# A change to a kernel

A Trainium2 kernel in Tile for eight cores. Each change is traced through the code before it is run; then its result is given, and at the end why.

## The inputs

From the reference program:

~~~python
kernel_name = 'mk_prb_d1_jaxref_r8_e028c8'
~~~

The reference program's inputs, by name, type and shape, before any split over the cores:

~~~text
L0_attn_x: bfloat16 [2, 1024, 128]
L0_attn_W: bfloat16 [128, 256]
L0_attn_b: bfloat16 [256]
L0_attn_gamma: bfloat16 [128]
L0_attn_beta: bfloat16 [128]
L0_ffn_g1: bfloat16 [128]
L0_ffn_g2: bfloat16 [128]
L0_ffn_w_down: bfloat16 [128, 64]
L0_ffn_wq: bfloat16 [64, 64]
L0_ffn_wk: bfloat16 [64, 64]
L0_ffn_wv: bfloat16 [64, 64]
L0_ffn_w_up: bfloat16 [64, 128]
L0_ffn_router_w: bfloat16 [128, 8]
L0_ffn_w1: bfloat16 [8, 128, 256]
L0_ffn_w2: bfloat16 [8, 256, 128]
L0_ffn_w3: bfloat16 [8, 128, 256]
~~~

## The kernel

This version passes the check below.

~~~python
import math
import numpy as np
import ml_dtypes
import concourse.bass as bass
from concourse import mybir
from concourse.replica_groups import get_dma_mask_from_physical
from concourse.libnrt import PhysicalAddress, logical_to_physical_core_id
DT = mybir.dt
ALU = mybir.AluOpType
ACTF = mybir.ActivationFunctionType
AX = mybir.AxisListType
F32, F32R, BF, FH = DT.float32, DT.float32r, DT.bfloat16, DT.float16
S, D, L, H, E, FF = 1024, 128, 64, 16, 8, 256
OFF = 68.0
NS = 32
BIG = 3.0e38
def input_shard_spec():
    return {"L0_attn_x": ("core_a", None, None)}
def _consts():
    bf = ml_dtypes.bfloat16
    p = np.arange(128)
    c0 = (1.0 + 1e-5) ** -0.5
    cen = (np.eye(128) - 1.0 / 128) * c0
    rowmask = (p[:, None] // 16 == np.arange(8)[None, :]).astype(np.float32)
    sel = np.zeros((128, 128), np.float32)
    for h in range(16):
        for e in range(2):
            for d in range(4):
                sel[4 * h + d, 8 * h + 4 * e + d] = 1
    pos = np.arange(S, dtype=np.float32)
    inv = (1.0 / np.float32(10000.0) ** (np.arange(0, 4, 2, dtype=np.float32) / np.float32(4))).astype(np.float32)
    ang = (pos[:, None] * inv[None, :]).astype(np.float32).astype(np.float64)
    co, si = np.cos(ang), np.sin(ang)
    tab = np.stack([co[:, 0], co[:, 0], co[:, 1], co[:, 1], -si[:, 0], si[:, 0], -si[:, 1], si[:, 1]], -1)
    tabk = tab.reshape(8, 128, 8).transpose(1, 0, 2).reshape(128, 64)
    par = (p[:, None] // 16 % 2 == np.arange(2)[None, :]).astype(np.float32)
    f32c = np.concatenate([cen, rowmask, tabk, np.eye(128), par], 1).astype(np.float32)
    hfc = np.eye(128).astype(np.float16).view(bf)
    bfc = np.concatenate([np.eye(128).astype(bf), sel.astype(bf), hfc], 1)
    jf, jb = [], []
    k = np.arange(128)
    i32 = np.arange(32)
    for j in range(4):
        own = tab.reshape(256, 4, 8)[:, j].reshape(2, 128, 8).transpose(1, 0, 2).reshape(128, 16) * 0.5
        m01 = np.where(k[:, None] <= 4 * i32[None, :] + j, BIG, 0.0)
        jf.append(np.concatenate([own, m01, m01 / BIG], 1))
        smask = np.where(np.arange(512)[None, :] <= 4 * p[:, None] + j, 0.0, -1e30)
        jb.append(smask)
    return f32c, bfc, np.stack(jf).astype(np.float32), np.stack(jb).astype(bf)
def kernel(tc, ins, outs):
    nc = tc.nc
    Pool, PE, DVE, ACT = mybir.EngineType.Pool, mybir.EngineType.PE, mybir.EngineType.DVE, mybir.EngineType.Activation
    V, A, G, T, Y = nc.vector, nc.scalar, nc.gpsimd, nc.tensor, nc.sync
    f32c_n, bfc_n, jf_n, jb_n = _consts()
    f32c_d = nc.inline_tensor(f32c_n, name="c_f32")
    bfc_d = nc.inline_tensor(bfc_n, name="c_bf")
    jf_d = nc.inline_tensor(jf_n, name="c_jf")
    jb_d = nc.inline_tensor(jb_n, name="c_jb")
    x = ins["L0_attn_x"]
    out = outs[0]
    g = lambda n: ins["L0_ffn_" + n]
    a_ = lambda n: ins["L0_attn_" + n]
    with tc.sbuf_pool(name="sb", bufs=1) as sb, tc.sbuf_pool(name="pp", bufs=5) as pp, \
            tc.psum_pool(name="ps", bufs=2) as ps:
        def st(shape, dt=F32, name=None):
            return sb.tile(shape, dt, name=name)
        def psS(dt=F32):
            return ps.tile([128, 1024 if dt == F32 else 2048], dt, name="psS" + str(dt), tag="S")
        def psM(dt=F32):
            return ps.tile([128, 512 if dt == F32 else 1024], dt, name="psM" + str(dt), tag="M")
        ev = [st([128, 2, 4, 128], BF, "ev%d" % u) for u in range(2)]
        mine = [st([128, 128], BF, "mine%d" % u) for u in range(2)]
        xt = st([128, 8, 128], BF, "xt")
        xo = st([128, 2, 128], BF, "xo")
        cen = st([128, 128], F32, "cen")
        fc = st([128, 202], F32, "fc")
        bc = st([128, 384], BF, "bc")
        jf = st([128, 80], F32, "jf")
        jb = st([128, 512], BF, "jb")
        wd = st([128, 64], BF, "wd")
        g1 = st([128, 1], BF, "g1")
        g2 = st([128, 1], BF, "g2")
        wraw = st([64, 2, 64], BF, "wraw")
        wvr = st([64, 64], BF, "wvr")
        gw = st([128, 256], BF, "gw")
        bcol = st([128, 2], BF, "bcol")
        gam = st([128, 128], BF, "gam")
        bet = st([128, 128], BF, "bet")
        wup = st([64, 128], BF, "wup")
        rw = st([128, 8], BF, "rw")
        w1 = st([128, E, FF], BF, "w1")
        w3 = st([128, E, FF], BF, "w3")
        w2 = st([128, E, 2, 128], BF, "w2")
        xv = x[0].rearrange("(c p) d -> p c d", p=128)
        pid_g = G.partition_id()
        j_g = pid_g % 4
        G.dma_start(out=xo[:], in_=x[0].rearrange("(c p j) d -> p c j d", p=128, j=4)[:, :, bass.ds(j_g, 1), :].rearrange("p c o d -> p c (o d)"))
        G.dma_start(out=jf[:], in_=jf_d[bass.ds(j_g, 1)].rearrange("o p f -> p (o f)"))
        G.dma_start(out=jb[:], in_=jb_d[bass.ds(j_g, 1)].rearrange("o p f -> p (o f)"))
        warm = st([128, 512], BF, "warm")
        onesf = st([128, 1], F32, "onesf")
        dmy = st([128, 1], F32, "dmy")
        V.memset(onesf[:], 1.0)
        A.activation(dmy[:], onesf[:], ACTF.Exp)
        Y.dma_start(out=wd[:], in_=g("w_down")[:, :])
        Y.dma_start(out=cen[:], in_=f32c_d[:, 0:128])
        Y.dma_start(out=xt[:, 0:4, :], in_=xv[:, 0:4, :])
        Y.dma_start(out=wraw[:, 0, :], in_=g("wk")[:, :])
        Y.dma_start(out=wraw[:, 1, :], in_=g("wq")[:, :])
        Y.dma_start(out=wvr[:], in_=g("wv")[:, :])
        Y.dma_start(out=fc[:], in_=f32c_d[:, 128:330])
        A.dma_start(out=g1[:], in_=g("g1").rearrange("(p o) -> p o", o=1))
        A.dma_start(out=bc[:], in_=bfc_d[:, :])
        A.dma_start(out=xt[:, 4:8, :], in_=xv[:, 4:8, :])
        j_v = V.partition_id() % 4
        rmask = fc[:, 0:8]
        tabk = fc[:, 8:72].rearrange("p (c f) -> p c f", c=8)
        idf = fc[:, 72:200]
        pmask = fc[:, 200:202]
        hc = bc[:, 256:384].bitcast(FH)
        idb = bc[:, 0:128]
        sel = bc[0:64, 128:256]
        tabq = jf[:, 0:16].rearrange("p (c f) -> p c f", c=2)
        m01 = jf[:, 16:48]
        mk1 = jf[:, 48:80]
        vaug = st([128, 8, 16, 36], F32R, "vaug")
        kslot = st([128, 8, 16, 16], FH, "kslot")
        qslot = st([128, 2, 16, 16], FH, "qslot")
        mhalf = st([128, 10, 1], F32, "mhalf")
        def rsq(o_, i_, eps):
            n = i_.free_size()
            V.tensor_scalar(out=o_, in0=i_, scalar1=eps, scalar2=None, op0=ALU.add)
            G.tensor_tensor(out=o_, in0=o_, in1=mhalf[:, 0:n, :] if len(o_.shape) == 3 else mhalf[:, 0:n, 0], op=ALU.pow)
        st6 = st([128, 10, 6], F32, "st6")
        mv = st([128, 10, 2], F32, "mv")
        r2 = st([128, 10, 1], F32, "r2")
        rr = st([128, 10, 1], F32, "rr")
        xT = st([128, 10, 128], BF, "xT")
        src = lambda c: xo[:, c, :] if c < 2 else xt[:, c - 2, :]
        def stats(c0, c1):
            for c in range(c0, c1):
                V.bn_stats(out=st6[:, c, :], in_=src(c))
                V.bn_aggr(out=mv[:, c, :], in_=st6[:, c, :])
        def x_transpose(c0, c1, eng):
            pt = psM(BF)
            for c in range(c0, c1):
                T.transpose(pt[:, (c - c0) * 128:(c - c0 + 1) * 128], src(c), idb)
            o_, i_ = xT[:, c0:c1, :], pt[:, 0:128 * (c1 - c0)].rearrange("p (c t) -> p c t", t=128)
            (A.copy(o_, i_) if eng is A else V.tensor_copy(o_, i_))
        def pw2(c0, c1):
            rsq(r2[:, c0:c1], mv[:, c0:c1, 1:2], 1e-10 / (1 + 1e-5))
        wdf = st([128, 64], F32, "wdf")
        g1f = st([128, 1], F32, "g1f")
        wdh = st([64, 128], FH, "wdh")
        wdl = st([64, 128], FH, "wdl")
        whi = st([128, 5, 64], FH, "whi")
        wlo = st([128, 5, 64], FH, "wlo")
        def rope_mul(psk, pss, tb, n, nm):
            kA = st([128, n, 16, 4], F32, nm + "A")
            kB = st([128, n, 16, 4], F32, nm + "B")
            bcst = lambda ap: ap.unsqueeze(2).to_broadcast([128, n, 16, 4])
            V.tensor_tensor(out=kA[:], in0=psk, in1=bcst(tb[:, :, 0:4]), op=ALU.mult)
            V.tensor_tensor(out=kB[:], in0=pss, in1=bcst(tb[:, :, 4:8]), op=ALU.mult)
            return kA, kB
        def rope_add(ab):
            V.tensor_tensor(out=ab[0][:], in0=ab[0][:], in1=ab[1][:], op=ALU.add)
            return ab[0]
        tk = st([128, 8, 8], F32, "tk")
        tq = st([128, 2, 8], F32, "tq")
        KT = st([128, 2, 1024], FH, "KT")
        def kv_mm(c0, c1, alloc):
            pk = alloc()
            n = c1 - c0
            pkv = pk[:, 0:256 * n].rearrange("p (c f) -> p c f", c=n)
            for c in range(c0, c1):
                o_ = pkv[:, c - c0, 0:192].rearrange("p (s f) -> p s f", s=3)
                T.matmul(o_, lhsT=xT[:, 2 + c, :], rhs=whi[:, 0::2, :], start=True, stop=False)
                T.matmul(o_, lhsT=xT[:, 2 + c, :], rhs=wlo[:, 0::2, :], start=False, stop=True)
            return pkv[:, :, 0:192].rearrange("p c (s h d) -> p c s h d", s=3, h=16)
        def k_mul(pkv, c0, c1):
            n = c1 - c0
            V.tensor_tensor(out=tk[:, c0:c1], in0=tabk[:, c0:c1], in1=r2[:, 2 + c0:2 + c1].to_broadcast([128, n, 8]), op=ALU.mult)
            ab = rope_mul(pkv[:, :, 0], pkv[:, :, 1], tk[:, c0:c1, :], n, "k%d" % c0)
            return rope_add(ab), c0, c1
        def k_hi(kk, eng=None):
            rk, c0, c1 = kk
            n = c1 - c0
            ks_ = kslot[:, c0:c1].rearrange("p c h s -> p (c h) s")
            rk_ = rk[:].rearrange("p c h d -> p (c h) d")
            o_, i_ = ks_[:, :, 0:8].rearrange("p x (t d) -> p x t d", t=2), rk_.unsqueeze(2).to_broadcast([128, n * 16, 2, 4])
            A.copy(o_, i_) if eng is A else V.tensor_copy(o_, i_)
            return ks_, rk_
        def k_lo(kk):
            ks_, rk_ = kk
            V.tensor_tensor(out=ks_[:, :, 8:12], in0=rk_, in1=ks_[:, :, 0:4], op=ALU.subtract)
        def k_trans(c0, c1):
            n = c1 - c0
            pt = psM(FH)
            for gg in range(2):
                for u in range(n):
                    T.transpose(pt[:, (gg * n + u) * 128:(gg * n + u + 1) * 128],
                                kslot[:, c0 + u, 8 * gg:8 * gg + 8, :].rearrange("p h s -> p (h s)"), hc)
            return pt[:, 0:256 * n].rearrange("p (a t) -> p a t", a=2)
        def k_evac(pt, c0, c1):
            V.tensor_copy(KT[:, :, c0 * 128:c1 * 128], pt)
        def v_mul(pkv, c0, c1):
            n = c1 - c0
            rv = st([128, n, 16, 4], F32, "rv%d" % c0)
            V.tensor_tensor(out=rv[:], in0=pkv[:, :, 2], in1=r2[:, 2 + c0:2 + c1, :].unsqueeze(3).to_broadcast([128, n, 16, 4]), op=ALU.mult)
            return rv, c0, c1
        def v_put(vv):
            rv, c0, c1 = vv
            va = vaug[:, c0:c1].rearrange("p c h e -> p (c h) e")
            rv_ = rv[:].rearrange("p c h d -> p (c h) d")
            G.tensor_copy(va[:, :, 0:4], rv_)
            G.tensor_tensor(out=va[:, :, 4:8], in0=rv_, in1=va[:, :, 0:4].bitcast(F32), op=ALU.subtract)
        def q_mm(u):
            pq = psM()
            o_ = pq[:, 0:128].rearrange("p (s f) -> p s f", s=2)
            T.matmul(o_, lhsT=xT[:, u, :], rhs=whi[:, 1:4:2, :], start=True, stop=False)
            T.matmul(o_, lhsT=xT[:, u, :], rhs=wlo[:, 1:4:2, :], start=False, stop=True)
            return pq[:, 0:128].rearrange("p (c s h d) -> p c s h d", c=1, s=2, h=16)
        def q_mul(pqv, u):
            V.tensor_tensor(out=tq[:, u:u + 1], in0=tabq[:, u:u + 1], in1=r2[:, u:u + 1].to_broadcast([128, 1, 8]), op=ALU.mult)
            return rope_add(rope_mul(pqv[:, :, 0], pqv[:, :, 1], tq[:, u:u + 1], 1, "q%d" % u)), u
        def q_hi(qq, eng=None):
            rq, u = qq
            qs_ = qslot[:, u]
            rq_ = rq[:, 0]
            o_, i_ = qs_.rearrange("p x (t d) -> p x t d", d=4)[:, :, 0:3:2, :], rq_.unsqueeze(2).to_broadcast([128, 16, 2, 4])
            A.copy(o_, i_) if eng is A else V.tensor_copy(o_, i_)
            return qs_, rq_
        def q_lo(qq):
            qs_, rq_ = qq
            V.tensor_tensor(out=qs_[:, :, 4:8], in0=rq_, in1=qs_[:, :, 0:4], op=ALU.subtract)
        qT = st([128, 2, 2, 128], FH, "qT")
        def q_trans(u):
            pt = psM(FH)
            for gg in range(2):
                T.transpose(pt[:, gg * 128:(gg + 1) * 128], qslot[:, u, 8 * gg:8 * gg + 8, :].rearrange("p h s -> p (h s)"), hc)
            return pt[:, 0:256]
        def q_evac(u, pts, eng=None):
            o_ = qT[:, u].rearrange("p a b -> p (a b)")
            A.copy(o_, pts) if eng is A else V.tensor_copy(o_, pts)
        qm = [[st([128, 2, 128], FH, "qm%d%d" % (u, i)) for i in range(2)] for u in range(2)]
        qxt = st([128, 128], FH, "qxt")
        def q_mask(u, pts):
            V.tensor_scalar(out=qm[u][0][:].rearrange("p a t -> p (a t)"), in0=pts[0], scalar1=pmask[:, 0:1], scalar2=None, op0=ALU.mult)
            A.activation(qm[u][1][:].rearrange("p a t -> p (a t)"), pts[1], ACTF.Copy, scale=pmask[:, 1:2])
        ksd = st([128, 2, 8, NS], FH, "ksd")
        mxs = st([128, 2, 16], F32, "mxs")
        def sample_mm(u):
            p1 = psM()
            for gg in range(2):
                o_ = p1[:, gg * 8 * NS:(gg + 1) * 8 * NS]
                T.matmul(o_, lhsT=qT[:, u, gg, :], rhs=ksd[:, gg].rearrange("p h k -> p (h k)"), start=True, stop=(u == 1))
                if u == 0:
                    T.matmul(o_.rearrange("p (h k) -> p h k", h=8), lhsT=idb,
                             rhs=jb[:, 0:NS].unsqueeze(1).to_broadcast([128, 8, NS]), start=False, stop=True)
            return p1
        def sample_max(u, p1):
            V.tensor_reduce(out=mxs[:, u, :], in_=p1[:, 0:16 * NS].rearrange("p (h k) -> p h k", h=16), axis=AX.X, op=ALU.max)
            V.tensor_scalar(out=qslot[:, u, :, 12:13], in0=mxs[:, u, :].unsqueeze(2), scalar1=-1.0, scalar2=-OFF, op0=ALU.mult, op1=ALU.add)
        xn = st([128, 8, 128], BF, "xn")
        xnT = st([128, 1024], BF, "xnT")
        xnf = st([128, 8, 128], F32, "xnf")
        xno = st([128, 2, 128], F32, "xno")
        bh = st([128, 3], F32, "bh")
        th = st([128, 1024], F32, "th")
        gv = st([128, 1024], F32, "gv")
        tkk = st([128, 1024], F32, "tkk")
        ga = st([128, 1024], F32, "ga")
        gb = st([128, 1024], F32, "gb")
        hs = st([128, 1024], F32, "hs")
        ho = st([128, 256], F32, "ho")
        base = st([128, 2, 128], F32, "base")
        yy = st([128, 2, 128], F32, "yy")
        mvy = st([128, 2, 2], F32, "mvy")
        sty = st([128, 2, 6], F32, "sty")
        ry = st([128, 2, 1], F32, "ry")
        wup8 = st([128, 128], F32, "wup8")
        g2s = st([128, 1], F32, "g2s")
        wr = st([128, 8], F32, "wr")
        def xn_(c0, c1):
            n = c1 - c0
            bc_ = lambda ap: ap.to_broadcast([128, n, 128])
            G.tensor_tensor(out=xnf[:, c0:c1, :], in0=xt[:, c0:c1, :], in1=bc_(mv[:, 2 + c0:2 + c1, 0:1]), op=ALU.subtract)
            G.tensor_tensor(out=xn[:, c0:c1, :], in0=xnf[:, c0:c1, :], in1=bc_(rr[:, 2 + c0:2 + c1, :]), op=ALU.mult)
        def xn_trans(k):
            pt = psM(BF)
            for c in range(4):
                T.transpose(pt[:, c * 128:(c + 1) * 128], xn[:, 4 * k + c, :], idb)
            return pt
        def xn_evac(k, pt):
            V.tensor_copy(xnT[:, k * 512:(k + 1) * 512], pt[:, 0:512])
        def proj(k, w):
            p_ = ps.tile([128, 512], F32, name="ph", tag="O") if w == 0 else psM()
            T.matmul(p_[:], lhsT=gw[:, w * 128:(w + 1) * 128], rhs=xnT[:, k * 512:(k + 1) * 512], start=True, stop=True)
            return p_
        def gate_h(k, ph):
            sl_ = slice(k * 512, (k + 1) * 512)
            A.activation(th[:, sl_], ph[:], ACTF.Tanh, scale=0.5, bias=bh[:, 0:1])
            G.tensor_scalar(out=th[:, sl_], in0=th[:, sl_], scalar1=0.5, scalar2=0.5, op0=ALU.mult, op1=ALU.add)
        def gate_k(k, pk_):
            sl_ = slice(k * 512, (k + 1) * 512)
            A.activation(tkk[:, sl_], pk_[:], ACTF.Tanh, scale=0.5, bias=bh[:, 1:2])
            G.tensor_scalar(out=ga[:, sl_], in0=tkk[:, sl_], scalar1=-0.5, scalar2=0.5, op0=ALU.mult, op1=ALU.add)
            if k == 1:
                G.tensor_scalar(out=tkk[:, sl_], in0=tkk[:, sl_], scalar1=-0.5, scalar2=-0.5, op0=ALU.mult, op1=ALU.add)
        def gval(k, ph):
            sl_ = slice(k * 512, (k + 1) * 512)
            V.scalar_tensor_tensor(out=gv[:, sl_], in0=ph[:], scalar=bh[:, 2:3], in1=th[:, sl_], op0=ALU.add, op1=ALU.max)
        def scan(i):
            sq = slice(i * 256, i * 256 + 256)
            if i < 2:
                V.scalar_tensor_tensor(out=gb[:, sq], in0=ga[:, sq], scalar=-1.0, in1=gv[:, sq], op0=ALU.add, op1=ALU.mult)
            else:
                G.tensor_tensor(out=gb[:, sq], in0=tkk[:, sq], in1=gv[:, sq], op=ALU.mult)
            V.tensor_tensor_scan(out=hs[:, sq], data0=ga[:, sq], data1=gb[:, sq],
                                 initial=0.0 if i == 0 else hs[:, sq.start - 1:sq.start], op0=ALU.mult, op1=ALU.add)
        def fill(pk1):
            kt1 = k_trans(1, 3)
            k_evac(kt1, 1, 3)
            xp = psM(BF)
            for c in range(6, 10):
                T.transpose(xp[:, (c - 6) * 128:(c - 5) * 128], src(c), idb)
            stats(5, 8)
            pw2(5, 7)
            yield
            V.tensor_copy(xT[:, 6:10, :], xp[:, 0:512].rearrange("p (c t) -> p c t", t=128))
            stats(8, 10)
            pw2(7, 10)
            rsq(rr[:], mv[:, :, 1:2], 1e-5)
            yield
            pk3 = kv_mm(3, 5, psM)
            yield
            k3 = k_mul(pk3, 3, 5)
            v3 = v_mul(pk3, 3, 5)
            k_lo(k_hi(k3))
            v_put(v3)
            pk5 = kv_mm(5, 7, psM)
            yield
            kt3 = k_trans(3, 5)
            k5 = k_mul(pk5, 5, 7)
            v5 = v_mul(pk5, 5, 7)
            v_put(v5)
            yield
            k_evac(kt3, 3, 5)
            k_lo(k_hi(k5))
            pk7 = kv_mm(7, 8, psM)
            xn_(0, 4)
            yield
            kt5 = k_trans(5, 7)
            k7 = k_mul(pk7, 7, 8)
            v7 = v_mul(pk7, 7, 8)
            v_put(v7)
            yield
            k_evac(kt5, 5, 7)
            k_lo(k_hi(k7))
            pq0 = q_mm(0)
            xn_(4, 8)
            yield
            kt7 = k_trans(7, 8)
            q0 = q_mul(pq0, 0)
            q_lo(q_hi(q0))
            yield
            k_evac(kt7, 7, 8)
            for c in range(2):
                V.tensor_scalar(out=xno[:, c, :], in0=xo[:, c, :], scalar1=mv[:, c, 0:1], scalar2=rr[:, c, :], op0=ALU.subtract, op1=ALU.mult)
            xp0 = xn_trans(0)
            yield
            qt0 = q_trans(0)
            xn_evac(0, xp0)
            yield
            q_evac(0, qt0)
            xp1 = xn_trans(1)
            ph = proj(0, 0)
            yield
            p1 = sample_mm(0)
            xn_evac(1, xp1)
            gate_h(0, ph)
            pk_ = proj(0, 1)
            yield
            sample_max(0, p1)
            gate_k(0, pk_)
            pw8 = psM()
            T.matmul(pw8[:, 0:128], lhsT=sel, rhs=wup[:], start=True, stop=True)
            yield
            V.tensor_copy(wup8[:], pw8[:, 0:128])
            qt0 = [q_trans(0), q_trans(0)]
            gval(0, ph)
            yield
            q_mask(0, qt0)
            ph = proj(1, 0)
            scan(0)
            yield
            gate_h(1, ph)
            pk_ = proj(1, 1)
            scan(1)
            yield
            gate_k(1, pk_)
            yield
            gval(1, ph)
            yield
            scan(2)
            yield
            scan(3)
            yield
            V.tensor_copy(ho[:].unsqueeze(2), hs[:].rearrange("p (i j) -> p i j", j=4)[:, :, bass.ds(j_v, 1)])
            pt = psM()
            for u in range(2):
                T.transpose(pt[:, u * 128:(u + 1) * 128], ho[:, u * 128:(u + 1) * 128], idf)
            yield
            V.tensor_tensor(out=yy[:], in0=xno[:], in1=pt[:, 0:256].rearrange("p (u d) -> p u d", u=2), op=ALU.subtract)
            for _ in range(12):
                yield
            for u in range(2):
                V.bn_stats(out=sty[:, u, :], in_=yy[:, u, :])
            for u in range(2):
                V.bn_aggr(out=mvy[:, u, :], in_=sty[:, u, :])
            rsq(ry[:], mvy[:, :, 1:2], 1e-6)
            for u in range(2):
                V.tensor_scalar(out=base[:, u, :], in0=yy[:, u, :], scalar1=mvy[:, u, 0:1], scalar2=ry[:, u, :], op0=ALU.subtract, op1=ALU.mult)
            G.tensor_tensor(out=base[:], in0=base[:], in1=gam[:].unsqueeze(1).to_broadcast([128, 2, 128]), op=ALU.mult)
            G.tensor_tensor(out=base[:], in0=base[:], in1=bet[:].unsqueeze(1).to_broadcast([128, 2, 128]), op=ALU.add)
            G.tensor_tensor(out=base[:], in0=base[:], in1=xo[:], op=ALU.add)
            yield
        def attention(us, fillers, started):
            todo = []
            for u in us:
                for b in range(4 * (u + 1)):
                    lo = max(0, 32 * b - 128 * u)
                    todo += [(u, b, lo, 128 - lo, c) for c in range(2)]
            N = len(todo)
            first = {u: min(t for t in range(N) if todo[t][0] == u) for u in us}
            last = {u: max(t for t in range(N) if todo[t][0] == u) for u in us}
            po, spt, Pt = {}, {}, {}
            def S_(t):
                u, b, lo, n, c = todo[t]
                spt[t] = s_ps = psS()
                for i in range(4):
                    for k in range(2):
                        gg, par = divmod(i, 2)
                        r0 = 32 * (2 * c + k)
                        T.matmul(s_ps[:, k * 512 + i * n:k * 512 + (i + 1) * n],
                                 lhsT=KT[r0:r0 + 32, gg, b * 128:(b + 1) * 128],
                                 rhs=qm[u][par][r0:r0 + 32, gg, lo:128], start=True, stop=True)
            def E_(t):
                u, b, lo, n, c = todo[t]
                Pt[t] = P = pp.tile([128, 2, 4, n], F32R, name="P", tag="P")
                A.activation(P[:].rearrange("p a h i -> p a (h i)"),
                             spt[t][:].rearrange("p (a c) -> p a c", a=2)[:, :, 0:4 * n], ACTF.Exp)
            def M_(t):
                u, b, lo, n, c = todo[t]
                if b >= 4 * u:
                    v = Pt[t][:, :, :, 0:32].rearrange("p a h i -> p (a h) i")
                    if True:
                        V.tensor_tensor(out=v, in0=v.bitcast(F32), in1=m01.unsqueeze(1).to_broadcast([128, 8, 32]), op=ALU.min)
                    else:
                        G.tensor_tensor(out=v, in0=v.bitcast(F32), in1=mk1.unsqueeze(1).to_broadcast([128, 8, 32]), op=ALU.mult)
            def PV_(t):
                u, b, lo, n, c = todo[t]
                if t == first[u]:
                    po[u] = ps.tile([36, 4, 128], F32, name="po%d" % u, tag="O")
                for k in range(2):
                    for i in range(4):
                        gg, par = divmod(i, 2)
                        h = 8 * gg + 2 * (2 * c + k) + par
                        gq, p_ = divmod(h, 4)
                        w0 = 36 * h - 9 * p_
                        T.matmul(po[u][:, gq, lo:128], lhsT=vaug[:, b].rearrange("p h e -> p (h e)")[:, w0:w0 + 36],
                                 rhs=Pt[t][:, k, i, :], start=(t == first[u] and k == 0 and i == 0), stop=(t == last[u] and k == 1 and i == 3), skip_group_check=True)
                if t == last[u]:
                    started(u, po[u])
            for t in range(N + 2):
                if t == 18:
                    yield
                if t < N:
                    S_(t)
                    E_(t)
                if 1 <= t <= N:
                    M_(t - 1)
                for f in fillers[1:]:
                    next(f, None)
                if t >= 2:
                    PV_(t - 2)
                for f in list(fillers):
                    next(f, None)
        xa = st([128, 2, 128], F32, "xa")
        xaT = st([128, 2, 128], F32, "xaT")
        ts = st([128, 2, 128], BF, "ts")
        tT = st([128, 2, 128], BF, "tT")
        ss = st([128, 2, 1], F32, "ss")
        r3 = st([128, 2, 1], F32, "r3")
        jnk = st([128, 2, 128], F32, "jnk")
        gate = st([128, 2, 8], F32, "gate")
        acc = st([128, 2, 2, 128], F32, "acc")
        lg = st([128, 2, 8], F32, "lg")
        m8 = st([128, 2, 8], F32, "m8")
        nb_ = st([128, 2, 1], F32, "nb")
        gs = st([128, 2, 2], F32, "gs")
        oT = st([36, 2, 4, 128], F32, "oT")
        rl = st([128, 2, 16, 1], F32, "rl")
        on = st([128, 2, 16, 8], F32, "on")
        onT = st([128, 2, 128], F32, "onT")
        okj = st([128, 16], F32, "okj")
        ones16 = st([128, 16], F32, "ones16")
        cnt = st([128, 2], F32, "cnt")
        oki = st([1, 2], DT.int32, "oki")
        def chain(u, po, check):
            A.copy(oT[:, u], po[:])
            yield
            pt = psM()
            for gq in range(4):
                T.transpose(pt[:, gq * 36:(gq + 1) * 36], oT[:, u, gq, :], idf[0:36, 0:36])
            yield
            ptv = pt[:, 0:144].rearrange("p (h e) -> p h e", h=16)
            V.reciprocal(rl[:, u], ptv[:, :, 8:9])
            V.tensor_tensor(out=on[:, u], in0=ptv[:, :, 0:8], in1=rl[:, u].to_broadcast([128, 16, 8]), op=ALU.mult)
            yield
            pt2 = psM()
            T.transpose(pt2[:, 0:128], on[:, u].rearrange("p h e -> p (h e)"), idf)
            yield
            V.tensor_copy(onT[:, u], pt2[:, 0:128])
            yield
            pu = psM()
            T.matmul(pu[:, 0:128], lhsT=onT[:, u], rhs=wup8[:], start=True, stop=True)
            yield
            V.tensor_tensor(out=xa[:, u, :], in0=xno[:, u, :], in1=pu[:, 0:128], op=ALU.add)
            V.scalar_tensor_tensor(out=jnk[:, u, :], in0=xa[:, u, :], scalar=1.0, in1=xa[:, u, :], op0=ALU.mult, op1=ALU.mult, accum_out=ss[:, u, :])
            rsq(r3[:, u, :], ss[:, u, :], 128e-5)
            yield
            pt = psM()
            T.transpose(pt[:, 0:128], xa[:, u, :], idf)
            yield
            A.copy(xaT[:, u, :], pt[:, 0:128])
            V.tensor_scalar(out=ts[:, u, :], in0=xa[:, u, :], scalar1=r3[:, u, :], scalar2=None, op0=ALU.mult)
            yield
            ptt = psM(BF)
            T.transpose(ptt[:, 0:128], ts[:, u, :], idb)
            pl = psM()
            T.matmul(pl[:, 0:8], lhsT=xaT[:, u, :], rhs=wr[:], start=True, stop=True)
            yield
            V.tensor_scalar(out=tT[:, u, :], in0=ptt[:, 0:128], scalar1=g2s[:], scalar2=None, op0=ALU.mult)
            V.tensor_copy(lg[:, u, :], pl[:, 0:8])
            V.max(out=m8[:, u, :], in_=lg[:, u, :])
            V.tensor_scalar(out=nb_[:, u, :], in0=m8[:, u, 0:1], scalar1=m8[:, u, 1:2], scalar2=r3[:, u, :], op0=ALU.subtract, op1=ALU.mult)
            if check:
                V.scalar_tensor_tensor(out=okj[:], in0=rl[:, u].rearrange("p h o -> p (h o)"), scalar=1e-32, in1=ones16[:], op0=ALU.is_gt, op1=ALU.mult, accum_out=cnt[:, u:u + 1])
            yield
            A.activation(nb_[:, u, :], nb_[:, u, :], ACTF.Tanh, scale=0.5)
            yield
            V.tensor_scalar(out=gs[:, u, 0:1], in0=nb_[:, u, :], scalar1=0.5, scalar2=0.5, op0=ALU.mult, op1=ALU.add)
            V.tensor_scalar(out=gs[:, u, 1:2], in0=nb_[:, u, :], scalar1=-0.5, scalar2=0.5, op0=ALU.mult, op1=ALU.add)
            V.tensor_scalar(out=gate[:, u, :], in0=lg[:, u, :], scalar1=m8[:, u, 0:1], scalar2=gs[:, u, 0:1], op0=ALU.is_equal, op1=ALU.mult)
            V.tensor_scalar(out=lg[:, u, :], in0=lg[:, u, :], scalar1=m8[:, u, 1:2], scalar2=gs[:, u, 1:2], op0=ALU.is_equal, op1=ALU.mult)
            V.tensor_tensor(out=gate[:, u, :], in0=gate[:, u, :], in1=lg[:, u, :], op=ALU.max)
            yield
        def moe(u, fillers):
            hid = {}
            def H_(i):
                ph2 = psS()
                phv = ph2[:].rearrange("p (e w f t) -> p e w f t", e=2, w=2, f=2)
                for q in range(2):
                    for wi, w in enumerate((w1, w3)):
                        for f in range(2):
                            T.matmul(phv[:, q, wi, f], lhsT=w[:, 2 * i + q, f * 128:(f + 1) * 128], rhs=tT[:, u, :], start=True, stop=True)
                pv = ph2[:].rearrange("p (e w c) -> p e w c", e=2, w=2)
                sl = pp.tile([128, 2, 256], BF, name="sl", tag="sl")
                A.activation(sl[:], pv[:, :, 0], ACTF.Silu)
                hid[i] = hd = pp.tile([128, 2, 2, 128], BF, name="hid", tag="hid")
                V.tensor_tensor(out=hd[:].rearrange("p e f t -> p e (f t)"), in0=sl[:], in1=pv[:, :, 1], op=ALU.mult)
            def Y_(i):
                py = ps.tile([128, 512], F32, name="py", tag="O")
                for q in range(2):
                    for f in range(2):
                        T.matmul(py[:, q * 128:(q + 1) * 128], lhsT=hid[i][:, q, f], rhs=w2[:, 2 * i + q, f, :], start=(f == 0), stop=(f == 1))
                for q in range(2):
                    e = 2 * i + q
                    a_q = acc[:, u, q, :]
                    prev = a_q if i else (xa, base)[q][:, u, :]
                    if q == 1 and i < 3:
                        gy = pp.tile([128, 128], F32, name="gy", tag="gy")
                        A.activation(gy[:], py[:, 128:256], ACTF.Copy, scale=gate[:, u, e:e + 1])
                        G.tensor_tensor(out=a_q, in0=gy[:], in1=prev, op=ALU.add)
                    else:
                        V.scalar_tensor_tensor(out=a_q, in0=py[:, q * 128:(q + 1) * 128], scalar=gate[:, u, e:e + 1],
                                               in1=prev, op0=ALU.mult, op1=ALU.add)
                if i == 3:
                    V.tensor_tensor(out=mine[u][:], in0=acc[:, u, 0, :], in1=acc[:, u, 1, :], op=ALU.add)
            for i in range(6):
                if i < 4:
                    H_(i)
                for f in fillers:
                    next(f, None)
                if i >= 2:
                    Y_(i - 2)
        with tc.manual_schedule(engines={PE, DVE, ACT, Pool}):
            V.memset(warm[:], 0.0)
            G.memset(ones16[:], 1.0)
            V.memset(vaug[:, 0:4, :, 9:36].bitcast(F32), 0.0)
            G.memset(mhalf[:], -0.5)
            G.memset(kslot[:, :, :, 12:16], 1.0)
            G.memset(qslot[:, :, :, 12:16], 0.0)
            pwm = ps.tile([128, 512], F32, name="pwm", tag="O")
            def heat(n):
                for k in range(n):
                    T.matmul(pwm[:], lhsT=warm[:, 0:128], rhs=warm[:], start=True, stop=True)
            heat(7)
            V.tensor_copy(g1f[:], g1[:])
            V.tensor_scalar(out=wdf[:], in0=wd[:], scalar1=g1f[:], scalar2=None, op0=ALU.mult)
            pw = psM()
            T.matmul(pw[0:64, 0:128], lhsT=wdf[:], rhs=cen[:], start=True, stop=True)
            A.copy(wdh[:], pw[0:64, 0:128])
            stats(2, 3)
            pw2(2, 3)
            x_transpose(2, 6, A)
            V.tensor_tensor(out=wdl[:], in0=pw[0:64, 0:128], in1=wdh[:], op=ALU.subtract)
            stats(0, 2)
            pw2(0, 2)
            stats(3, 5)
            pw = psM()
            pwv = pw[:, 0:320].rearrange("p (a f) -> p a f", a=5)
            swo = pwv[:, 2:4, :].rearrange("p m (a two) -> p m a two", two=2)
            swi = wraw[:].rearrange("p m (a two) -> p m a two", two=2)
            for i, w_ in enumerate((wdh, wdl)):
                T.matmul(pwv[:, 0:2, :], lhsT=w_[:], rhs=wraw[:], start=(i == 0), stop=False, skip_group_check=True)
                T.matmul(swo[:, :, :, 0], lhsT=w_[:], rhs=swi[:, :, :, 1], start=False, stop=False, skip_group_check=True)
                T.matmul(swo[:, :, :, 1], lhsT=w_[:], rhs=swi[:, :, :, 0], start=False, stop=False, skip_group_check=True)
                T.matmul(pwv[:, 4, :], lhsT=w_[:], rhs=wvr[:], start=False, stop=(i == 1), skip_group_check=True)
            A.copy(whi[:], pwv)
            x_transpose(0, 2, A)
            V.tensor_tensor(out=wlo[:], in0=pwv, in1=whi[:], op=ALU.subtract)
            pw2(3, 5)
            heat(2)
            pk0 = kv_mm(0, 1, psS)
            pq1 = q_mm(1)
            k0 = k_hi(k_mul(pk0, 0, 1), A)
            q1 = q_hi(q_mul(pq1, 1), A)
            pk1 = kv_mm(1, 3, psS)
            k_lo(k0)
            q_lo(q1)
            heat(3)
            kt0 = k_trans(0, 1)
            qt1 = q_trans(1)
            for gg in range(2):
                V.tensor_tensor(out=ksd[:, gg], in0=kt0[:, gg, 0:NS].unsqueeze(1).to_broadcast([128, 8, NS]),
                                in1=rmask.unsqueeze(2).to_broadcast([128, 8, NS]), op=ALU.mult)
            q_evac(1, qt1, A)
            A.copy(KT[:, :, 0:128], kt0)
            heat(1)
            p1 = sample_mm(1)
            heat(3)
            k1 = k_hi(k_mul(pk1, 1, 3), A)
            sample_max(1, p1)
            qt1 = [q_trans(1), q_trans(1)]
            heat(1)
            k_lo(k1)
            q_mask(1, qt1)
            v0 = v_mul(pk0, 0, 1)
            v1 = v_mul(pk1, 1, 3)
            V.tensor_copy(vaug[:, :, :, 8:9].rearrange("p c h o -> p (c h) o"), onesf[:].unsqueeze(2).to_broadcast([128, 128, 1]))
            v_put(v0)
            v_put(v1)
            G.memset(vaug[:, 4:8, :, 9:36].bitcast(F32), 0.0)
            Y.dma_start(out=gw[:], in_=a_("W")[:, :])
            Y.dma_start(out=bcol[:], in_=a_("b").rearrange("(a p) -> p a", a=2))
            Y.dma_start(out=wup[:], in_=g("w_up")[:, :])
            Y.dma_start(out=rw[:], in_=g("router_w")[:, :])
            Y.dma_start(out=g2[:], in_=g("g2").rearrange("(p o) -> p o", o=1))
            Y.dma_start(out=gam[:], in_=a_("gamma")[:].partition_broadcast(128))
            Y.dma_start(out=bet[:], in_=a_("beta")[:].partition_broadcast(128))
            Y.dma_start(out=w1[:], in_=g("w1").rearrange("e d f -> d e f"))
            Y.dma_start(out=w3[:], in_=g("w3").rearrange("e d f -> d e f"))
            Y.dma_start(out=w2[:], in_=g("w2").rearrange("e (a p) d -> p e a d", p=128))
            for u in range(2):
                G.memset(ev[u][:].rearrange("p b c d -> p (b c d)").bitcast(F32), 0.0)
            V.tensor_scalar(out=bh[:, 0:2], in0=bcol[:], scalar1=0.5, scalar2=None, op0=ALU.mult)
            V.tensor_scalar(out=bh[:, 2:3], in0=bcol[:, 0:1], scalar1=0.5, scalar2=None, op0=ALU.add)
            V.tensor_scalar(out=g2s[:], in0=g2[:], scalar1=math.sqrt(128.0), scalar2=None, op0=ALU.mult)
            V.tensor_scalar(out=wr[:], in0=rw[:], scalar1=g2s[:], scalar2=None, op0=ALU.mult)
            fl = fill(pk1)
            chs, active = {}, [fl]
            def started(u, po):
                chs[u] = chain(u, po, True)
                if u == 1:
                    active.append(chs[u])
            att = attention((1, 0), active, started)
            next(att)
        if True:
            for _ in att:
                pass
            ch0, ch1 = chs[0], chs[1]
            next(ch0)
            A.activation(dmy[0:36], oT[:, 0, 0, 0:1], ACTF.Silu)
            for _ in ch1:
                pass
            for _ in ch0:
                pass
            for _ in fl:
                pass
            def refine():
                for u in range(2):
                    for h in range(16):
                        gg, hh = divmod(h, 8)
                        V.tensor_scalar(out=qxt[:], in0=qm[u][h % 2][:, gg, :], scalar1=rmask[:, hh:hh + 1], scalar2=None, op0=ALU.mult)
                        p1 = psS()
                        for kc in range(u + 1):
                            o_ = p1[:, kc * 512:(kc + 1) * 512]
                            T.matmul(o_, lhsT=qxt[:], rhs=KT[:, gg, kc * 512:(kc + 1) * 512], start=True, stop=kc < u)
                            if kc == u:
                                T.matmul(o_, lhsT=idb, rhs=jb[:], start=False, stop=True)
                        V.tensor_reduce(out=mxs[:, u, h:h + 1], in_=p1[:, 0:512 * (u + 1)], axis=AX.X, op=ALU.max)
                    V.tensor_tensor(out=mxs[:, u, :], in0=qslot[:, u, :, 12], in1=mxs[:, u, :], op=ALU.subtract)
                    V.tensor_copy(qslot[:, u, :, 12:13], mxs[:, u, :].unsqueeze(2))
                    q_mask(u, [q_trans(u), q_trans(u)])
            moe(1, [])
            pf = psM()
            T.matmul(pf[0:1, 0:2], lhsT=onesf[:], rhs=cnt[:], start=True, stop=True)
            V.tensor_copy(oki[:, 0:1], pf[0:1, 0:1])
            V.tensor_tensor(out=oki[:, 1:2], in0=oki[:, 0:1], in1=pf[0:1, 1:2], op=ALU.add)
            moe(0, [])
            okv = nc.values_load(oki[0:1, 1:2], engines=[PE, DVE, ACT, Pool, mybir.EngineType.SP])
            with tc.If(okv != 4096, preferred_fallthrough_block=False):
                refine()
                for _ in attention((1, 0), [], lambda u, po: [0 for _ in chain(u, po, False)]):
                    pass
                for u in (1, 0):
                    moe(u, [])
            with tc.collective(replica_groups=[list(range(8))], shared_outs=[ev[0][:], ev[1][:]], sems=2) as cc:
                def gather(u):
                    recv = cc.sems[1 - u]
                    for arm in tc.SwitchCoreId([Pool], n=128):
                        r = arm.logical % 8
                        base_l = arm.logical - r
                        pa = lambda l: logical_to_physical_core_id(l, 0)
                        if r == 0:
                            rinc = sum(bin(get_dma_mask_from_physical(pa(base_l + q), pa(base_l))).count("1") for q in range(1, 8))
                            if u == 1:
                                cc.wait_entry_barrier(synchronizes=[])
                            cc.wait_inc(recv, rinc, acquire=[ev[u][:]])
                        else:
                            tgt = pa(base_l)
                            mask = get_dma_mask_from_physical(arm.pa.phys, tgt)
                            ta = PhysicalAddress.from_phys(tgt)
                            cc.remote_dma(ev[u][:, r // 4, r % 4, :], mine[u][:], remote_sem=recv, pid=ta.pnc, routing_id=ta.rid, dma_engine_mask=mask)
                gather(1)
                gather(0)
            ov = out.rearrange("b (c p j) d -> c p b j d", c=2, j=4)
            for u in (1, 0):
                (A, Y)[u].dma_start(out=ov[u, :, 0, 0], in_=mine[u][:])
            for u in (1, 0):
                Y.dma_start(out=ov[u, :, 1], in_=ev[u][:, 1])
                A.dma_start(out=ov[u, :, 0, 1:4], in_=ev[u][:, 0, 1:4])
~~~

## The check

Each version is built for the chip and then run in the instruction-level simulator with its race detector on. The run must end, and the outputs must be finite and agree with the reference within bounds. A version can fail by a data race, a semaphore race, a deadlock, NaN or inf, wrong values, a read of memory that it has not written, or a refusal by the build. The simulator fills memory that was never written with NaN and refuses most reads of bytes that still belong to an earlier tile. Tile gives a tile its slot at its first write; tiles of one tag take their slots in the order in which the code first writes them, while other ready work may be reordered; a deadlock over slots is found when the kernel is built.

## Change 1, to the kernel above

~~~diff
--- before.py
+++ after.py
@@ -129,7 +129,7 @@
         mhalf = st([128, 10, 1], F32, "mhalf")
         def rsq(o_, i_, eps):
             n = i_.free_size()
-            V.tensor_scalar(out=o_, in0=i_, scalar1=eps, scalar2=None, op0=ALU.add)
+            G.tensor_scalar(out=o_, in0=i_, scalar1=eps, scalar2=None, op0=ALU.add)
             G.tensor_tensor(out=o_, in0=o_, in1=mhalf[:, 0:n, :] if len(o_.shape) == 3 else mhalf[:, 0:n, 0], op=ALU.pow)
         st6 = st([128, 10, 6], F32, "st6")
         mv = st([128, 10, 2], F32, "mv")
@@ -572,6 +572,8 @@
                 V.tensor_tensor(out=hd[:].rearrange("p e f t -> p e (f t)"), in0=sl[:], in1=pv[:, :, 1], op=ALU.mult)
             def Y_(i):
                 py = ps.tile([128, 512], F32, name="py", tag="O")
+                for _ in range(2):
+                    T.matmul(py[:, 256:512], lhsT=warm[:, 0:128], rhs=warm[:, 0:256], start=False, stop=True, skip_group_check=True)
                 for q in range(2):
                     for f in range(2):
                         T.matmul(py[:, q * 128:(q + 1) * 128], lhsT=hid[i][:, q, f], rhs=w2[:, 2 * i + q, f, :], start=(f == 0), stop=(f == 1))
~~~

### Trace

1. Hunks.
   - Hunk 1: in `rsq`, the add of `eps` moves from `V.tensor_scalar` to `G.tensor_scalar`. Operands are `o_` (`r2`, `rr`, `r3`, `ry`) and `i_` (`mv`, `mvy`, `ss`).
   - Hunk 2: `Y_` gains two matmuls into `py[:, 256:512]`, with `warm[:, 0:128]` and `warm[:, 0:256]`, `start=False`, before the real ones. It touches PSUM tag "O" (two slots of one bank).

2. Hunk 1, legality. `mv`, `mvy`, `ss` and all the outputs come from `st`, so they are F32 in SBUF; no PSUM reaches the Pool engine. `G.tensor_scalar` with two immediates already runs in `gate_h`; here there is one immediate and `op1` is absent. The shapes `[128,n,1]` and `[128,1]` are unchanged. Legal.

3. Hunk 1, ordering. Can the Pool queue stall for ever inside `manual_schedule`? The old `pow` on Pool already waited on the DVE add, which followed `bn_aggr`. Now the Pool add waits on `bn_aggr` directly, at the same place in the Pool queue. The first call is `pw2(2, 3)` after `stats(2, 3)`, and `G.memset(mhalf[:], -0.5)` is earlier. The next Pool instruction reads `o_`, a tracked dependency whose semaphore Tile generates. In the chain, `ss` is written by `accum_out=ss[:, u, :]` just before. No new cycle, no missing writer.

4. Hunk 1, values. `eps` is 1e-10/(1+1e-5), 1e-5, 1e-6 or 128e-5, added in fp32 as before; `pow` with -0.5 was already on Pool. This closes.

5. Hunk 2, operands. `warm` is `[128,512]` BF, zeroed by `V.memset(warm[:], 0.0)`, in a bufs=1 pool with its own name and never rewritten. K=128, M=128 and N=256 fit columns 256..511 of the 2 KiB bank. Each product is exactly 0.

6. Hunk 2, slots. The first write of `py` is now the filler, which does not depend on `hid[i]`, so it can be ready early. Can that starve the tag? Earlier "O" tiles are `pwm`, both `ph` and both `po`; all are first written before any `py`. Each `py` is released by its own gate reads, which need only `hid` and `gate`, and `H_` uses tag "S". No slot cycle follows.

7. Hunk 2, the real sums. The matmul for q=0, f=0 has `start=True`; it clears the written bits of the bank and overwrites columns 0..127. q=1 does the same for 128..255 after q=0 is complete. The evacuations read `py[:, q * 128:(q + 1) * 128]` and `py[:, 128:256]` only. Columns 256..511 reach no output, so wrong values do not follow.

8. Hunk 2, what the filler itself reads. With `start=False`, does it overwrite or add? The Trainium skill (PSUM page) states that such a matmul adds where the written bit is set and overwrites where it is clear, and that the bits belong to physical PSUM, so they survive a change of tile. At the first `Y_(0)` of `moe(1)` the slot comes from a `po` or `ph`. `po` is `[36, 4, 128]`: its only `start=True` is at t == first, k=0, i=0, and later matmuls set the bits for gq 2 and 3, which are columns 256..511, over the quadrants of its 36 partitions. `ph` sets all 512 columns on all partitions. Nothing in the new `py` has cleared them.

9. So the first filler adds 0 to bytes last written by an earlier tile: old bytes are read in order to accumulate. On partitions 36..127, a slot that only ever held `po` could even hold NaN fill. The second filler adds again. The next trips differ: after Y_(0), q=1's `start=True` leaves the bits of 256..511 clear, so a later `py` in that slot overwrites. The fault therefore falls on the first use of each slot, at `Y_(0)` and `Y_(1)` of `moe(1)`, on every schedule.

10. Does `heat` excuse it? `heat` uses `start=True` into `pwm`, so it never reads. `po` and `pwv` begin with a `start=True` in their bank before any `start=False`. `skip_group_check=True` silences the group test but not the bits. No line clears the bank between slot handover and the filler.

11. Other places. A bank conflict on handover closes: Tile makes the filler wait for the earlier tile's readers (`A.copy(oT[:, u], po[:])`, `gval`), and the later reads of `py` wait for PE. The `If` branch reuses the same `Y_` with no other buffer.

12. Forecast. Hunk 1 is sound. The certain event is the filler's accumulate into a fresh `py` whose written bits are still set by `po` or `ph`: a read of another tile's bytes, first met at `Y_(0)` of `moe(1)`. NaN on never-written partitions is second. A pass remains possible only if the accumulate does not count as a read, since columns 256..511 are never evacuated.

Verdict before the run: it reads memory that it has not written, or goes out of bounds (chance of passing: 36 in 100).

### Result

The version read memory that it had not written, or went out of bounds.

~~~text
concourse.bass_interp.WorkerFailure: Worker process crashed during simulation: 1 (exit code 1), 2 (exit code 1), 3 (exit code 1), 4 (exit code 1), 5 (exit code 1), 6 (exit code 1), 7 (exit code 1), 8 (exit code 1)
Worker 1 raised RuntimeError: Attempt to read data for psum tensor py_1144 (id: 76) accessed memory that's potentially conflicting with
- po1_431 (line 464, id: 19)
(The other workers' errors are in this exception's `raised`, and on stderr.)
~~~

## Trying a fix

Steps 8 and 9 found it. The new filler, with `start=False`, accumulates into `py_1144`, whose bank still holds bytes of `po1_431`, so all eight workers stop on that read. The filler has to overwrite, as `heat` does, so its `start` becomes `True`.

~~~diff
--- before.py
+++ after.py
@@ -574,5 +574,5 @@
                 py = ps.tile([128, 512], F32, name="py", tag="O")
                 for _ in range(2):
-                    T.matmul(py[:, 256:512], lhsT=warm[:, 0:128], rhs=warm[:, 0:256], start=False, stop=True, skip_group_check=True)
+                    T.matmul(py[:, 256:512], lhsT=warm[:, 0:128], rhs=warm[:, 0:256], start=True, stop=True, skip_group_check=True)
                 for q in range(2):
                     for f in range(2):
~~~

Both fillers now clear the bank's bits and write zeros to columns 256..511 without reading them. They come before the first real matmul of `py`, which has its own `start=True`, so no partial sum loses its bits. Columns 0..255 are evacuated as before. No tile, slot or byte is added. The remaining risk is a later fault that the early stop hid, such as the Pool add in `rsq` for the chains; its operands look sound. Chance of passing: 93 in 100.

The patched version passed the check.

The run confirms that overwriting fillers are accepted in both `moe` calls; it was not run on a chip. The patch cures the read and keeps the fillers and the Pool add, giving up only `start=False`. The second filler could have kept it, since the first has by then overwritten those columns of `py` with zeros; no run tested either alone. "all eight workers stop on that read" overstates: eight crashed, but only Worker 1's error is printed.

## Why change 1 failed

The PSUM page of the Trainium skill supplies the rule: a matmul without `first_mm` adds where the written bit is set, and the bits belong to physical PSUM, not to the tile. Before the change, the first write of `py` was a `start=(f == 0)` matmul, which clears the bank's bits and overwrites, so nothing left by `po` was ever added to.

On a chip the output should be unharmed (not run): columns 256..511 of `py` are never evacuated, and the following `start=True` matmuls overwrite columns 0..255.

The trace in hindsight. The forecast was right, by the right cause. Steps 8 and 9 decided it.

Step 11 is false in "The `If` branch reuses the same `Y_` with no other buffer": before its `moe` calls that branch runs `attention((1, 0), [], ...)`, which allocates two new `po` tiles in tag "O" and sets the bits again.

Step 9 guessed in "at `Y_(0)` and `Y_(1)` of `moe(1)`, on every schedule": the code does not print which slot each `py` gets. For the `py` that the message names, step 8's "a `po` or `ph`" is settled as `po1`. Step 6 is false in "which need only `hid` and `gate`": the `V.scalar_tensor_tensor` that reads `py` also takes `prev`, which is `xa` or `acc` there; each is written without waiting for a later `py`, so its conclusion stands.

Step 12's second fault, NaN on partitions never written, was shown by no run; the patched version overwrites all 128 partitions of those columns, so it cannot add to such fill. Steps 2 to 4 on the Pool add agree with the pass of the patched version, which keeps it.

To carry over. When a change puts a `start=False` matmul first into a fresh PSUM tile, check whether written bits can still be set in those columns, left by an earlier tile in that bank or by an earlier kernel. In this check, columns that nobody evacuates still count, since the accumulate itself is a read.
